# Outlook attention, group norms and a binarised depthwise convolution block

A Trainium2 kernel in raw Bass, and a series of changes to it. Each change is traced through the code, then its result is given.

The kernel pipelines 32 images through five calls of `body` forms, where `s1` loads, normalises and forms softmax weights for one image, `s2` applies the attention to the image before it, and `cv` normalises, convolves and stores the one before that. Each body has 64 slots, and the table `AT` places most pieces of work in slots; a piece placed at 64 or later runs in the next body. Logits go from TensorE through PSUM into `att[h]` for two halves of the windows, and `MAX`, `SUB`, `EXP`, `SUM`, `INV`, `UP` and `MUL` turn them into softmax weights scaled by 4096, which are split into two fp16 parts and restacked by DMA. The compute engines count their pieces on semaphores, most skipped pieces included, and `upto` and `done` compute most of the values that waiting engines need.

## The inputs

The reference program's inputs, by name, type and shape:

~~~text
x: float32 [32, 56, 56, 96]
L0_conv_W_v: float32 [96, 96]
L0_conv_W_a: float32 [96, 972]
L0_conv_b_a: float32 [972]
L0_conv_W_o: float32 [96, 96]
L0_conv_b_o: float32 [96]
L1_conv_w: float32 [3, 3, 96, 1]
~~~

## The kernel

This version passes the check below.

~~~python
import concourse.bass as bass
from concourse import mybir
from contextlib import ExitStack
BATCH, SIDE, CH = 32, 56, 96
HEADS, DIM, TAPS = 12, 8, 3
GROUP = 3
WIN = SIDE // 2
GRID = WIN + 1
PIX = SIDE * SIDE
PAD_P = SIDE + 2
PAD_V = SIDE + 3
TP, TT = 112, PIX // 112
HALF = WIN // 2
UNIT = HALF * WIN
ROWS = (HALF + 1, HALF)
PIX0 = (0, SIDE // 2 - 1)
PIXN = (SIDE // 2 + 2, SIDE // 2 + 1)
V_ROWS = 2 * (HALF - 1) + 5
KK = TAPS * TAPS
QN = KK * HEADS
PN = TAPS * HEADS
SCALE = float(DIM) ** -0.5
AXIS = {
    0: [(0, [(0, 1, 0)]), (1, [(0, 1, 1)]), (2, [(0, 1, 2)])],
    1: [(0, [(0, 2, 0)]), (1, [(0, 2, 1)]), (2, [(0, 2, 2), (1, 0, 0)]), (3, [(1, 0, 1)]), (4, [(1, 0, 2)])],
}
CLASSES = [(1, 1), (1, 0), (0, 1), (0, 0)]
TERMS = [(c, rv, cv, [(r, cols[0], TAPS if len(cols) == 2 else cols[0][1]) for r in rows])
         for c, (pr, pc) in enumerate(CLASSES) for rv, rows in AXIS[pr] for cv, cols in AXIS[pc]]
SLOTS = len(TERMS) // 2
LAST = [max(n for n, t in enumerate(TERMS) if t[0] == c) // 2 for c in range(4)]
BODY = 2 * SLOTS
LAG = 3
PRODUCTS = 4
V_CUTS = ((0, 8, 16, 23, 30), (0, 8, 15, 22, 29))
PARTS = 2
STACKED = PARTS * (TAPS + 1) * HEADS
SELS = TAPS + 1
PART_UP = 4096.0
V, LOG, IN, OUT, GA, GB = "values", "logits", "in", "out", "mean", "variance"
MAX, SUM, INV = "maximum", "sum", "inverse"
SUB, MUL, LOW = "less the maximum", "times the inverse", "second part"
EXP, UP, HIGH = "exponential", "scaled up", "first part"
AT = {
    "not pre": (0, 3, 8, 9, 10, 14, 15, 16, 22, 28, 33, 39, 46, 51, 54),
    V: ((27, 30, 33, 33), (62, 63, 65, 67)),
    LOG: ((19, 19, 21, 21, 21, 22, 22, 23, 23), (39, 39, 42, 43, 48, 48, 48, 51, 53)),
    IN: (5, 7, 7, 8, 9, 10, 10),
    OUT: (55, 56, 56, 57, 59, 59, 60),
    GA: (13, 5),
    GB: (17, 10),
    "gn scale": (15, 9),
    "squares": (13, 7),
    "pooled": (9, 34),
    "pool normed": (17, 37),
    MAX: ((24, 24, 27, 27), (56, 57, 57, 58)),
    SUB: ((26, 27, 28, 29, 30, 30, 32, 33, 34), (58, 59, 59, 62, 64, 64, 64, 65, 66)),
    EXP: ((33, 36, 37), (64, 65, 67)),
    SUM: ((36, 37, 38, 39), (70, 71, 73, 73)),
    INV: ((41, 43), (74, 75)),
    UP: ((42,), (76,)),
    MUL: ((44, 44, 45, 46, 47, 47, 48, 48, 49), (75, 76, 77, 78, 78, 79, 82, 83, 84)),
    HIGH: ((47, 48, 49), (81, 83, 86)),
    LOW: ((48, 49, 51, 51, 52, 52, 53, 54, 54), (81, 81, 84, 84, 85, 87, 88, 88, 88)),
    "normed": (18, 33),
    "start x1": 4,
    "start acc": 1,
    "rimmed": 10,
    "centred": (12, 14, 15),
    "taps": (14, 17, 18, 18, 19, 20, 20, 21, 25, 29, 30, 31, 32, 34, 35, 45, 48, 48, 48, 50, 50, 52, 53, 53),
}
PRE = [g for g in range(BODY)
       if TERMS[2 * (g % SLOTS)][0] == TERMS[2 * (g % SLOTS) + 1][0] and g not in AT["not pre"]]
CUTS = (0, 19, 38, SIDE)
TAP_N = 3 * (KK - 1)
assert len(AT["taps"]) == TAP_N
def pieces(*kinds):
    return sorted([(at % BODY, at // BODY, kind, h, n) for kind in kinds for h in range(2)
                   for n, at in enumerate(AT[kind][h])], key=lambda p: p[0])
USES = sorted(pieces(V, LOG) + [(at, 0, kind, g, 0) for kind in (GA, GB) for g, at in enumerate(AT[kind])]
              + [(at, 0, kind, 0, n) for kind in (IN, OUT) for n, at in enumerate(AT[kind])], key=lambda p: p[0])
assert len(USES) % 2 == 0
SOFT = pieces(MAX, SUM, INV)
FINE = pieces(SUB, MUL, LOW)
SMOOTH = pieces(EXP, UP, HIGH)
def done(listed, home, *what):
    n = next(n for n, p in enumerate(listed) if p[2:] == what)
    return upto(len(listed), home + listed[n][1], n + 1)
def upto(per_body, i, n):
    return (i + 1) * per_body + n
def build_program(nc, x, W_v, W_a, b_a, W_o, b_o, w_conv, ident, group, select, out):
    F32, F16 = mybir.dt.float32, mybir.dt.float16
    ALU, ACT, AX = mybir.AluOpType, mybir.ActivationFunctionType, mybir.AxisListType
    ctx = ExitStack()
    with ctx:
        def sb(name, shape, dt=F32):
            return ctx.enter_context(nc.sbuf_tensor(name, shape, dt))
        def sem(name):
            return ctx.enter_context(nc.semaphore(name))
        idn = sb("idn", [TP, TP])
        grp = sb("grp", [CH, CH])
        sel = sb("sel", [STACKED, SELS, CH], F16)
        wv = sb("wv", [CH, CH])
        wo = sb("wo", [CH, CH])
        wa = sb("wa", [CH, KK, KK, HEADS])
        ba = sb("ba", [QN, KK])
        bo = sb("bo", [CH, 1])
        wc = sb("wc", [CH, KK])
        sg = sb("sg", [CH, KK])
        sg2 = sb("sg2", [CH, KK])
        half_neg = sb("half_neg", [CH, 1])
        eps = sb("eps", [CH, 1])
        quarter = sb("quarter", [CH, 1])
        one = sb("one", [CH, 1])
        centre = sb("centre", [CH, 3])
        tok_in = sb("tok_in", [TP, TT, CH])
        tok_out = sb("tok_out", [TP, 2, 4, CH])
        X0 = sb("X0", [CH, PIX])
        XN = sb("XN", [CH, PIXN[0], SIDE])
        X1 = sb("X1", [CH, SIDE, SIDE])
        ACC = sb("ACC", [CH, SIDE, SIDE])
        XP = sb("XP", [CH, PAD_P, PAD_P])
        VAL = [sb(f"VAL{h}", [CH, V_ROWS, PAD_V]) for h in range(2)]
        pc = sb("pc", [CH, PIXN[0], WIN])
        pooled = sb("pooled", [CH, ROWS[0], WIN])
        att = [sb(f"att{h}", [QN, KK, ROWS[h] * WIN]) for h in range(2)]
        top = [sb(f"top{h}", [QN, ROWS[h] * WIN]) for h in range(2)]
        parts = [sb(f"part{p}", [QN, KK, ROWS[0], GRID], F16) for p in range(PARTS)]
        stack = [sb(f"stack{h}", [STACKED, TAPS, KK, HALF + 1, GRID], F16) for h in range(2)]
        prod = sb("prod", [CH, PRODUCTS, 2, UNIT])
        sums = sb("sums", [CH, 2, 7])
        squares = sb("squares", [CH, 2, 2])
        spill = sb("spill", [CH, 7])
        nmean = sb("nmean", [CH, 2])
        gvar = sb("gvar", [CH, 2])
        gve = sb("gve", [CH, 2])
        rstd = sb("rstd", [CH, 2])
        rstd_4 = sb("rstd_4", [CH, 1])
        shift = sb("shift", [CH, 2])
        bc = [ctx.enter_context(nc.psum_tensor(f"bc{b}", [128, 2, 512], F32)) for b in range(2)]
        acc = [ctx.enter_context(nc.psum_tensor(f"acc{b}", [128, 512], F32)) for b in range(2)]
        side = [ctx.enter_context(nc.psum_tensor(f"side{b}", [128, 512], F32)) for b in range(2)]
        weights_in = sem("weights_in")
        weights_up = sem("weights_up")
        pads_zero = sem("pads_zero")
        rims_zero = sem("rims_zero")
        bcast_full = sem("bcast_full")
        prod_ready = sem("prod_ready")
        summed = sem("summed")
        y_added = sem("y_added")
        side_full = sem("side_full")
        side_read = sem("side_read")
        xn_ready = sem("xn_ready")
        pool_step = sem("pool_step")
        pool_normed = sem("pool_normed")
        soft_step = sem("soft_step")
        fine_step = sem("fine_step")
        smooth_step = sem("smooth_step")
        pre_added = sem("pre_added")
        stacked = [sem(f"stacked{h}") for h in range(2)]
        gn_square = sem("gn_square")
        gn_scale = sem("gn_scale")
        acc_init = sem("acc_init")
        x1_init = sem("x1_init")
        xp_ready = sem("xp_ready")
        centred = sem("centred")
        tapped = sem("tapped")
        x_in = sem("x_in")
        y_out = [sem(f"y_out{b}") for b in range(2)]
        N_W = 8 + KK
        N_PADS = 4 + 2 + PARTS
        RESTACK = 16 * 4 * PARTS * TAPS // 2
        x_v = x.rearrange("b h w c -> b (h w) c").rearrange("b (p t) c -> b p t c", t=TT)
        out_v = out.rearrange("b h w c -> b (h w) c").rearrange("b (p t) c -> b p t c", t=TT)
        X0t = X0[:, :].rearrange("c (p t) -> c t p", t=TT)
        ACCf = ACC[:, :, :].rearrange("c h w -> c (h w)")
        ACCt = ACCf.rearrange("c (p t) -> c t p", t=TT)
        X0i = X0[:, :].rearrange("c (h w) -> c h w", w=SIDE)
        wa_in = X1[:, :, :].rearrange("c h w -> c (h w)")[:, 0:KK * QN]
        sel_in = ACCf[0:STACKED, 0:SELS * CH].rearrange("r (s c) -> r s c", c=CH)
        def a4(h):
            return att[h][:, :, :].rearrange("r k (i j) -> r k i j", j=WIN)
        def use_on(use, s1, s2, cv):
            _, late, kind, which, _ = use
            if kind == OUT or (kind in (GA, GB) and which == 1):
                return cv
            return s2 if late else s1
        def chunks(kind, g):
            return 1 if g else (7 if kind == GA else 2)
        def store_no(i, k):
            return 16 * ((4 - k % 2) * (i - 1) + k // 2 + 1)
        def until(eng, sm, value):
            if not isinstance(value, int) or value > 0:
                eng.wait_ge(sm, value)
        def skip(eng, sm, n=1):
            eng.drain().then_inc(sm, n)
        def steps(eng, body):
            body(-1, True, False, False)
            body(0, True, True, False)
            with eng.Fori(1, BATCH - 1) as i:
                body(i, True, True, True)
            body(BATCH - 1, False, True, True)
            body(BATCH, False, False, True)
        block = ctx.enter_context(nc.Block())
        @block.sync
        def _(sp):
            for dst, src in ((idn[:, :], ident), (grp[:, :], group), (wv[:, :], W_v), (wo[:, :], W_o),
                             (bo[:, :], b_o.rearrange("(c o) -> c o", o=1)),
                             (wa_in, W_a)):
                sp.dma_start(dst, src).then_inc(weights_in, 16)
            sp.dma_start(sel_in, select).then_inc(weights_in, 16)
            ba_v = b_a.rearrange("(n q k) -> q n k", n=HEADS, q=KK)
            for q in range(KK):
                sp.dma_start(ba[q * HEADS:(q + 1) * HEADS, :], ba_v[q]).then_inc(weights_in, 16)
            sp.dma_start(wc[:, :], w_conv).then_inc(weights_in, 16)
            for b in range(2):
                sp.sem_inc(y_out[b], 16)
            def restack(home, h):
                for p, (sm, listed, last) in enumerate(((smooth_step, SMOOTH, (HIGH, h, 2)),
                                                        (fine_step, FINE, (LOW, h, KK - 1)))):
                    until(sp, sm, done(listed, home, *last))
                    for q in range(TAPS):
                        sp.dma_start(stack[h][p * PN:(p + 1) * PN, q, :, 0:ROWS[h], :],
                                     parts[p][q * PN:(q + 1) * PN, :, 0:ROWS[h], :]).then_inc(stacked[h], 16)
                        row = PARTS * PN + p * HEADS
                        n = ROWS[h] * GRID - 1
                        sp.dma_start(
                            stack[h][row:row + HEADS, q].rearrange("r (a b) i j -> r a b (i j)", b=TAPS)[:, :, 2, 0:n],
                            parts[p][q * PN:q * PN + HEADS].rearrange("r (a b) i j -> r a b (i j)", b=TAPS)[:, :, 0, 1:n + 1],
                        ).then_inc(stacked[h], 16)
            def body(i, s1, s2, cv):
                if s1:
                    until(sp, side_full, done(USES, i - 1, IN, 0, 6))
                    sp.dma_start(tok_in[:, :, :], x_v[i + 1]).then_inc(x_in, 16)
                if not s2 and not cv:
                    sp.wait_ge(rims_zero, 2)
                if s2:
                    restack(i - 1, 1)
                if s1:
                    restack(i, 0)
            steps(sp, body)
            for b in range(2):
                sp.wait_ge(y_out[b], store_no(BATCH + 1, b))
        @block.gpsimd
        def _(pool):
            nc.gpsimd.memset(half_neg[:, :], -0.5).then_inc(pads_zero, 1)
            nc.gpsimd.memset(quarter[:, :], 0.25).then_inc(pads_zero, 1)
            nc.gpsimd.memset(one[:, :], 1.0).then_inc(pads_zero, 1)
            nc.gpsimd.memset(eps[:, :], 1e-5).then_inc(pads_zero, 1)
            for h in range(2):
                nc.gpsimd.memset(VAL[h][:, :, :], 0.0).then_inc(pads_zero, 1)
            for p in range(PARTS):
                nc.gpsimd.memset(parts[p][:, :, :, :], 0.0).then_inc(pads_zero, 1)
            pool.wait_ge(pads_zero, N_PADS)
            pool.wait_ge(weights_up, 8)
            def pooling(i, h):
                n = 0 if h == 0 else 2
                until(pool, side_read, done(USES, i, IN, 0, 6))
                until(pool, pool_step, upto(4, i, n))
                r0 = 2 * (HALF if h else 0)
                nr = 2 * min(ROWS[h], WIN)
                xv = X0i[:, r0:r0 + nr, :].rearrange("c r (w two) -> c r w two", two=2)
                nc.gpsimd.tensor_tensor(pc[:, 0:nr, :], xv[:, :, :, 0], xv[:, :, :, 1],
                                        ALU.add).then_inc(pool_step, 1)
                until(pool, pool_step, upto(4, i, n + 1))
                until(pool, side_full, done(USES, i if h else i - 1, LOG, 1 - h, KK - 1))
                pv = pc[:, 0:nr, :].rearrange("c (r two) w -> c r two w", two=2)
                nc.gpsimd.tensor_tensor(pooled[:, 0:ROWS[h], :], pv[:, :, 0, :], pv[:, :, 1, :],
                                        ALU.add).then_inc(pool_step, 1)
            def fine(home, what, h, k):
                if what == SUB:
                    if k == 0:
                        until(pool, soft_step, done(SOFT, home, MAX, h, 3))
                    nc.gpsimd.tensor_tensor(att[h][:, k, :], att[h][:, k, :], top[h][:, :],
                                            ALU.subtract).then_inc(fine_step, 1)
                elif what == MUL:
                    if k == 0:
                        until(pool, smooth_step, done(SMOOTH, home, UP, h, 0))
                    nc.gpsimd.tensor_tensor(att[h][:, k, :], att[h][:, k, :], top[h][:, :],
                                            ALU.mult).then_inc(fine_step, 1)
                else:
                    until(pool, smooth_step, done(SMOOTH, home, HIGH, h, k // 3))
                    low, high = (parts[p][:, k, 0:ROWS[h], 0:WIN] for p in (1, 0))
                    nc.gpsimd.tensor_tensor(low, a4(h)[:, k], high,
                                            ALU.subtract).then_inc(fine_step, 1)
            def pre_add(i, g):
                until(pool, prod_ready, upto(BODY, i, g + 1))
                p = prod[:, g % PRODUCTS, :, :]
                nc.gpsimd.tensor_tensor(p[:, 0, :], p[:, 0, :], p[:, 1, :], ALU.add).then_inc(pre_added, 1)
            def norm_scale(i, g):
                n = 0 if g else 6
                c = slice(g, g + 1)
                until(pool, side_read, done(USES, i, GB, g, 0))
                nc.gpsimd.tensor_tensor(gve[:, c], eps[:, :], gvar[:, c], ALU.subtract).then_inc(gn_scale, 1)
                until(pool, gn_scale, upto(10, i, n + 1))
                nc.gpsimd.tensor_tensor(rstd[:, c], gve[:, c], half_neg[:, :], ALU.pow).then_inc(gn_scale, 1)
                until(pool, gn_scale, upto(10, i, n + 2))
                nc.gpsimd.tensor_tensor(shift[:, c], nmean[:, c], rstd[:, c], ALU.mult).then_inc(gn_scale, 1)
                if g:
                    s = sg[:, KK // 2:KK // 2 + 1]
                    nc.gpsimd.tensor_tensor(centre[:, 0:1], s, rstd[:, c], ALU.mult).then_inc(gn_scale, 1)
                    until(pool, gn_scale, upto(10, i, n + 4))
                    nc.gpsimd.tensor_tensor(centre[:, 1:2], centre[:, 0:1], one[:, :], ALU.add).then_inc(gn_scale, 1)
                    nc.gpsimd.tensor_tensor(centre[:, 2:3], s, shift[:, c], ALU.mult).then_inc(gn_scale, 1)
                else:
                    nc.gpsimd.tensor_tensor(rstd_4[:, :], rstd[:, c], quarter[:, :], ALU.mult).then_inc(gn_scale, 1)
            def body(i, s1, s2, cv):
                for g in range(BODY):
                    h, s = divmod(g, SLOTS)
                    if g in PRE:
                        if s2:
                            pre_add(i, g)
                        elif g == PRE[0]:
                            skip(pool, pre_added, len(PRE))
                    for at, late, *what in FINE:
                        if at == g:
                            if s2 if late else s1:
                                fine(i - late, *what)
                            else:
                                skip(pool, fine_step)
                    for at, do, sm, n, which in ((AT["gn scale"][1], lambda: norm_scale(i, 1), gn_scale, 6, cv),
                                                 (AT["gn scale"][0], lambda: norm_scale(i, 0), gn_scale, 4, s1),
                                                 (AT["pooled"][0], lambda: pooling(i, 0), pool_step, 2, s1),
                                                 (AT["pooled"][1], lambda: pooling(i, 1), pool_step, 2, s1)):
                        if at == g:
                            if which:
                                do()
                            else:
                                skip(pool, sm, n)
            steps(pool, body)
        @block.scalar
        def _(act):
            act.wait_ge(weights_in, 16 * N_W)
            def read_use(i, n, late, kind, which, k):
                bank = side[n % 2]
                until(act, side_full, upto(len(USES), i, n + 1))
                if kind == V:
                    h = which
                    r0, r1 = V_CUTS[h][k], V_CUTS[h][k + 1]
                    if k == 0:
                        until(act, prod_ready, upto(BODY, i - late, BODY if h else SLOTS))
                    top_row = 1 - h
                    ins = nc.scalar.activation(
                        VAL[h][:, top_row + r0:top_row + r1, 1:1 + SIDE],
                        bank[0:CH, 0:(r1 - r0) * SIDE].rearrange("c (r w) -> c r w", w=SIDE), ACT.Identity)
                elif kind == LOG:
                    h, cols = which, ROWS[which] * WIN
                    until(act, fine_step, done(FINE, i - 1, LOW, h, k))
                    ins = nc.scalar.activation(att[h][:, k, :], bank[0:QN, 0:cols],
                                               ACT.Identity, bias=ba[:, k:k + 1])
                elif kind == IN:
                    if k == 0:
                        until(act, x1_init, upto(1, i, 1))
                        until(act, pool_step, upto(4, i, 0))
                    ins = nc.scalar.activation(X0t[:, 4 * k:4 * k + 4, :],
                                               bank[0:CH, 0:4 * TP].rearrange("c (t p) -> c t p", t=4), ACT.Identity,
                                               accum_out=sums[:, 0, k:k + 1])
                elif kind == OUT:
                    act.wait_ge(y_out[k % 2], store_no(i, k))
                    ins = nc.scalar.activation(tok_out[:, k % 2, :, :],
                                               bank[0:TP, 0:4 * CH].rearrange("p (t c) -> p t c", t=4), ACT.Identity)
                else:
                    g = which
                    n_in = chunks(kind, g)
                    ins = nc.scalar.activation(spill[:, 0:n_in], bank[0:CH, 0:n_in], ACT.Identity,
                                               accum_out=(nmean if kind == GA else gvar)[:, g:g + 1])
                ins.then_inc(side_read, 1)
            def store(i, k):
                until(act, side_read, done(USES, i, OUT, 0, k))
                act.dma_start(out_v[i - 1, :, 4 * k:4 * k + 4, :], tok_out[:, k % 2, :, :]).then_inc(y_out[k % 2], 16)
            def smooth(home, what, h, n):
                if what == EXP:
                    a = att[h][:, 3 * n:3 * n + 3, :]
                    until(act, fine_step, done(FINE, home, SUB, h, 3 * n + 2))
                    ins = nc.scalar.activation(a, a, ACT.Exp, scale=SCALE)
                elif what == UP:
                    until(act, soft_step, done(SOFT, home, INV, h, 1))
                    ins = nc.scalar.activation(top[h][:, :], top[h][:, :], ACT.Identity, scale=PART_UP)
                else:
                    until(act, fine_step, done(FINE, home, MUL, h, 3 * n + 2))
                    if n == 0:
                        until(act, stacked[1 - h], RESTACK * (home + 1 + h))
                        until(act, bcast_full, upto(BODY, home, BODY if h else SLOTS))
                    ins = nc.scalar.activation(parts[0][:, 3 * n:3 * n + 3, 0:ROWS[h], 0:WIN], a4(h)[:, 3 * n:3 * n + 3],
                                               ACT.Identity)
                ins.then_inc(smooth_step, 1)
            def normed(i, h):
                if h == 0:
                    until(act, gn_scale, upto(10, i, 10))
                until(act, side_read, done(USES, i if h else i - 1, V, 1 - h, 3))
                rows = slice(PIX0[h], PIX0[h] + PIXN[h])
                nc.scalar.activation(XN[:, 0:PIXN[h], :], X0i[:, rows, :], ACT.Identity,
                                     bias=shift[:, 0:1], scale=rstd[:, 0:1]).then_inc(xn_ready, 1)
            def pool_norm(i, h):
                until(act, gn_scale, upto(10, i, 10))
                until(act, pool_step, upto(4, i, 2 * h + 2))
                p = pooled[:, 0:ROWS[h], :]
                nc.scalar.activation(p, p, ACT.Identity, bias=shift[:, 0:1],
                                     scale=rstd_4[:, :]).then_inc(pool_normed, 1)
            def start_acc(i):
                until(act, y_added, upto(8, i, 0))
                nc.scalar.activation(ACC[:, :, :], X1[:, :, :], ACT.Identity,
                                     accum_out=sums[:, 1, 0:1]).then_inc(acc_init, 1)
            def square_1(i):
                until(act, side_read, done(USES, i, GA, 1, 0))
                until(act, tapped, upto(TAP_N, i, 0))
                nc.scalar.activation(XP[:, 1:1 + SIDE, 1:1 + SIDE], ACC[:, :, :], ACT.Square, bias=nmean[:, 1:2],
                                     accum_out=squares[:, 1, 0:1]).then_inc(gn_square, 1)
            def square_0(i, n):
                if n == 0:
                    until(act, side_read, done(USES, i, GA, 0, 0))
                    until(act, side_read, done(USES, i - 1, V, 1, 3))
                else:
                    until(act, gn_square, upto(3, i, 2))
                rows = slice(n * WIN, (n + 1) * WIN)
                nc.scalar.activation(XN[:, 0:WIN, :], X0i[:, rows, :], ACT.Square, bias=nmean[:, 0:1],
                                     accum_out=squares[:, 0, n:n + 1]).then_inc(gn_square, 1)
            def start_x1(i):
                until(act, acc_init, upto(1, i, 1))
                until(act, side_read, done(USES, i - 1, IN, 0, 6))
                nc.scalar.activation(X1[:, :, :], X0i, ACT.Identity, bias=bo[:, 0:1]).then_inc(x1_init, 1)
            def rimmed(i):
                until(act, gn_scale, upto(10, i, 3))
                nc.scalar.activation(XP[:, 1:1 + SIDE, 1:1 + SIDE], ACC[:, :, :], ACT.Identity,
                                     bias=shift[:, 1:2], scale=rstd[:, 1:2]).then_inc(xp_ready, 1)
            def centre_tap(i, part):
                until(act, gn_scale, upto(10, i, 6))
                until(act, xp_ready, upto(1, i, 1))
                a = ACC[:, CUTS[part]:CUTS[part + 1], :]
                nc.scalar.activation(a, a, ACT.Identity, bias=centre[:, 2:3], scale=centre[:, 1:2]).then_inc(centred, 1)
            def body(i, s1, s2, cv):
                more = [(at, smooth, (i - late, *what), smooth_step, s2 if late else s1) for at, late, *what in SMOOTH]
                more += [(AT["squares"][0], square_0, (i, n), gn_square, s1) for n in range(2)]
                more += [(AT["start acc"], start_acc, (i,), acc_init, cv), (AT["start x1"], start_x1, (i,), x1_init, s2),
                        (AT["squares"][1], square_1, (i,), gn_square, cv),
                         *((at, centre_tap, (i, n), centred, cv) for n, at in enumerate(AT["centred"])),
                         (AT["rimmed"], rimmed, (i,), xp_ready, cv),
                         *((AT["pool normed"][h], pool_norm, (i, h), pool_normed, s1) for h in range(2))]
                more += [(AT["normed"][h], normed, (i, h), xn_ready, s1) for h in range(2)]
                for g in range(BODY):
                    if g == AT[V][0][0] and not s2 and not cv:
                        act.wait_ge(pads_zero, N_PADS)
                    for n, use in enumerate(USES):
                        if use[0] == g:
                            if use_on(use, s1, s2, cv):
                                read_use(i, n, *use[1:])
                            else:
                                skip(act, side_read)
                            if use[2] == OUT and cv:
                                store(i, use[4])
                    for at, do, what, sm, on in more:
                        if at == g:
                            if on:
                                do(*what)
                            else:
                                skip(act, sm)
            steps(act, body)
        @block.vector
        def _(dve):
            dve.wait_ge(weights_in, 16 * N_W)
            nc.vector.tensor_copy(wa[:, :, :, :], wa_in.rearrange("c (n q k) -> c k q n", n=HEADS, q=KK)).then_inc(
                weights_up, 1)
            nc.vector.tensor_copy(sel[:, :, :], sel_in).then_inc(weights_up, 1)
            nc.vector.tensor_scalar(wc[:, :], wc[:, :], -1.0, 1.0, ALU.max, ALU.min).then_inc(weights_up, 1)
            dve.wait_ge(weights_up, 3)
            nc.vector.tensor_scalar(sg[:, :], wc[:, :], 0.0, None, ALU.is_gt).then_inc(weights_up, 1)
            nc.vector.tensor_scalar(sg2[:, :], wc[:, :], 0.0, None, ALU.is_lt).then_inc(weights_up, 1)
            dve.wait_ge(weights_up, 5)
            nc.vector.tensor_tensor(sg[:, :], sg[:, :], sg2[:, :], ALU.subtract).then_inc(weights_up, 1)
            dve.wait_ge(weights_up, 6)
            nc.vector.tensor_tensor(sg[:, :], sg[:, :], wc[:, :], ALU.subtract).then_inc(weights_up, 1)
            dve.wait_ge(weights_up, 7)
            nc.vector.tensor_tensor(sg[:, :], sg[:, :], wc[:, :], ALU.add).then_inc(weights_up, 1)
            for h in range(2):
                nc.vector.memset(stack[h][:, :, :, :, :], 0.0).then_inc(rims_zero, 1)
            nc.vector.memset(XP[:, :, :], 0.0).then_inc(rims_zero, 1)
            dve.wait_ge(weights_up, 8)
            def product(i, g):
                h, s = divmod(g, SLOTS)
                if s == 0:
                    until(dve, side_read, done(USES, i - 1, V, h, 3))
                (_, r0, c0, _), (_, r1, c1, _) = TERMS[2 * s:2 * s + 2]
                v0 = VAL[h][:, r0:r0 + 2 * HALF - 1:2, c0:c0 + 2 * WIN - 1:2]
                v = bass.AP(v0.tensor, v0.offset, [v0.ap[0], [(r1 - r0) * PAD_V + c1 - c0, 2], *v0.ap[1:]])
                until(dve, bcast_full, upto(BODY, i, g + 1))
                until(dve, summed, upto(BODY, i, g + 1 - PRODUCTS))
                b = bc[g % 2][0:CH, :, 0:UNIT].rearrange("c a (i j) -> c a i j", j=WIN)
                nc.vector.tensor_tensor(prod[:, g % PRODUCTS, :, :].rearrange("c a (i j) -> c a i j", j=WIN),
                                        b, v, ALU.mult).then_inc(prod_ready, 1)
            def add_class(i, h, c):
                until(dve, summed, upto(BODY, i, h * SLOTS + LAST[c] + 1))
                if h == 0 and c == 0:
                    until(dve, x1_init, upto(1, i, 1))
                pr, pq = CLASSES[c]
                r0 = 2 * HALF * h + pr
                xv = X1[:, r0:r0 + 2 * HALF - 1:2, pq:pq + 2 * WIN - 1:2]
                nc.vector.tensor_tensor(xv, acc[c % 2][0:CH, 0:UNIT].rearrange("c (i j) -> c i j", j=WIN), xv,
                                        ALU.add).then_inc(y_added, 1)
            def soft(home, what, h, n):
                w = ROWS[h] * WIN
                c = slice(n * w // 4, (n + 1) * w // 4)
                by_window = att[h][:, :, :].rearrange("r k n -> r n k")
                if what == MAX:
                    if n == 0:
                        until(dve, side_read, done(USES, home, LOG, h, KK - 1))
                        until(dve, fine_step, done(FINE, home - 1, MUL, h, KK - 1))
                    ins = nc.vector.tensor_reduce(top[h][:, c], by_window[:, c, :], AX.X, ALU.max)
                elif what == SUM:
                    if n == 0:
                        until(dve, smooth_step, done(SMOOTH, home, EXP, h, 2))
                    ins = nc.vector.tensor_reduce(top[h][:, c], by_window[:, c, :], AX.X, ALU.add)
                else:
                    c = slice(n * w // 2, (n + 1) * w // 2)
                    until(dve, soft_step, done(SOFT, home, SUM, h, 2 * n + 1))
                    ins = nc.vector.reciprocal(top[h][:, c], top[h][:, c])
                ins.then_inc(soft_step, 1)
            def tap(i, n):
                t, part = divmod(n, 3)
                t += t >= KK // 2
                ty, tx = divmod(t, TAPS)
                r0, r1 = CUTS[part], CUTS[part + 1]
                if n == 0:
                    until(dve, xp_ready, upto(1, i, 1))
                if n < 3:
                    until(dve, centred, upto(3, i, n + 1))
                else:
                    until(dve, tapped, upto(TAP_N, i, n - 2))
                a = ACC[:, r0:r1, :]
                nc.vector.scalar_tensor_tensor(a, XP[:, r0 + ty:r1 + ty, tx:tx + SIDE], sg[:, t:t + 1], a,
                                               ALU.mult, ALU.add).then_inc(tapped, 1)
            add_at = {min(LAST[c] + LAG + 1, SLOTS - 1): c for c in range(3)}
            def body(i, s1, s2, cv):
                plan = [(at, soft, (i - late, *what), soft_step, s2 if late else s1) for at, late, *what in SOFT]
                plan += [(at, tap, (i, n), tapped, cv) for n, at in enumerate(AT["taps"])]
                for g in range(BODY):
                    h, s = divmod(g, SLOTS)
                    if s2:
                        product(i, g)
                    elif s == 0 and s1:
                        skip(dve, prod_ready, SLOTS)
                        skip(dve, y_added, 4)
                    if s2 and s in add_at:
                        add_class(i, h, add_at[s])
                    if s == LAG - 1 and (s2 if h else cv):
                        add_class(i if h else i - 1, 1 - h, 3)
                    for at, do, what, sm, on in plan:
                        if at == g:
                            if on:
                                do(*what)
                            else:
                                skip(dve, sm)
            steps(dve, body)
        @block.tensor
        def _(pe):
            pe.wait_ge(weights_in, 16 * N_W)
            pe.wait_ge(weights_up, 2)
            def fill_use(i, n, late, kind, which, k):
                bank = side[n % 2]
                until(pe, side_read, upto(len(USES), i, n - 1))
                if kind == V:
                    h = which
                    r0, r1 = V_CUTS[h][k], V_CUTS[h][k + 1]
                    if k == 0:
                        until(pe, xn_ready, upto(2, i - late, h + 1))
                    last = nc.tensor.matmul(bank[0:CH, 0:(r1 - r0) * SIDE], wv[:, :], XN[:, r0:r1, :],
                                            start=True, stop=True)
                elif kind == LOG:
                    h = which
                    if k == 0:
                        until(pe, pool_normed, upto(2, i, h + 1))
                    last = nc.tensor.matmul(bank[0:QN, 0:ROWS[h] * WIN], wa[:, k, :, :],
                                            pooled[:, 0:ROWS[h], :], start=True, stop=True)
                elif kind == IN:
                    if k == 0:
                        until(pe, x_in, 16 * (i + 2))
                    for t in range(4):
                        last = nc.tensor.transpose(bank[0:CH, t * TP:(t + 1) * TP], tok_in[:, 4 * k + t, :], idn[:, :])
                elif kind == OUT:
                    if k == 0:
                        until(pe, tapped, upto(TAP_N, i, TAP_N))
                    for t in range(4):
                        last = nc.tensor.transpose(bank[0:TP, t * CH:(t + 1) * CH], ACCt[:, 4 * k + t, :],
                                                   idn[0:CH, 0:CH])
                else:
                    g = which
                    if kind == GB:
                        until(pe, gn_square, upto(3, i, 1 if g else 3))
                    elif g:
                        until(pe, acc_init, upto(1, i, 1))
                    else:
                        until(pe, side_read, done(USES, i, IN, 0, 6))
                    src = (sums if kind == GA else squares)[:, g, 0:chunks(kind, g)]
                    last = nc.tensor.matmul(bank[0:CH, 0:chunks(kind, g)], grp[:, :], src, start=True, stop=True)
                last.then_inc(side_full, 1)
            def broadcast(i, g):
                h, s = divmod(g, SLOTS)
                if s == 0:
                    until(pe, stacked[h], RESTACK * (i + 1))
                until(pe, prod_ready, upto(BODY, i, g - 1))
                for a in range(2):
                    _, _, _, who = TERMS[2 * s + a]
                    for n, ((si, qi, ki), (sj, qj, kj), which) in enumerate(who):
                        last = nc.tensor.matmul(
                            bc[g % 2][0:CH, a, 0:UNIT], sel[:, which, :],
                            stack[h][:, qi, ki * TAPS + kj, si:si + HALF, sj:sj + WIN],
                            start=(n == 0), stop=(n == len(who) - 1))
                last.then_inc(bcast_full, 1)
            def add_up(i, g):
                h, s = divmod(g, SLOTS)
                if g in PRE:
                    until(pe, pre_added, upto(len(PRE), i, PRE.index(g) + 1))
                else:
                    until(pe, prod_ready, upto(BODY, i, g + 1))
                for a in range(1 if g in PRE else 2):
                    t = 2 * s + a
                    c = TERMS[t][0]
                    first = t == 0 or TERMS[t - 1][0] != c
                    if first:
                        until(pe, y_added, upto(8, i, 4 * h + c - 1))
                    last = nc.tensor.matmul(acc[c % 2][0:CH, 0:UNIT], wo[:, :], prod[:, g % PRODUCTS, a, :],
                                            start=first, stop=s == LAST[c] and (
                                                g in PRE or t == 2 * s + 1 or TERMS[t + 1][0] != c))
                last.then_inc(summed, 1)
            def body(i, s1, s2, cv):
                for g in range(BODY):
                    h, s = divmod(g, SLOTS)
                    if s2:
                        broadcast(i, g)
                        if g >= LAG:
                            add_up(i, g - LAG)
                    elif s1 and s == 0:
                        skip(pe, bcast_full, SLOTS)
                        skip(pe, summed, SLOTS)
                    if g < LAG and cv:
                        add_up(i - 1, BODY + g - LAG)
                    for n, use in enumerate(USES):
                        if use[0] == g:
                            if use_on(use, s1, s2, cv):
                                fill_use(i, n, *use[1:])
                            else:
                                skip(pe, side_full)
            steps(pe, body)
_INS = ["x", "L0_conv_W_v", "L0_conv_W_a", "L0_conv_b_a", "L0_conv_W_o", "L0_conv_b_o", "L1_conv_w"]
def kernel(**inputs):
    import numpy as np
    from concourse import bacc
    from concourse.bass_utils import run_bass_kernel_spmd
    ident = np.eye(TP, dtype=np.float32)
    chan = np.arange(CH)
    group = np.where(chan[:, None] // GROUP == chan[None, :] // GROUP, np.float32(-1.0 / (GROUP * PIX)), np.float32(0.0))
    row = np.arange(STACKED)
    shifted = row >= PARTS * PN
    head = row % HEADS == chan[:, None] // DIM
    column = np.where(shifted, TAPS, row // HEADS % TAPS)
    fed = [column == q for q in range(TAPS)] + [(column == TAPS - 1) | shifted]
    select = np.ascontiguousarray((np.stack(fed)[:, None, :] & head[None]).transpose(2, 0, 1)) * np.float32(1 / PART_UP)
    nc = bacc.Bacc("TRN2", target_bir_lowering=False, num_devices=1)
    arrays, args = {}, []
    for name in _INS:
        arrays["in_" + name] = np.ascontiguousarray(inputs[name])
    arrays["in_L1_conv_w"] = np.ascontiguousarray(np.asarray(inputs["L1_conv_w"]).reshape(KK, CH).T)
    arrays["ident"], arrays["group"], arrays["select"] = ident, group, select
    for name, a in arrays.items():
        args.append(nc.dram_tensor(name, a.shape, mybir.dt.from_np(a.dtype), kind="ExternalInput").ap())
    args.append(nc.dram_tensor("out", (BATCH, SIDE, SIDE, CH), mybir.dt.float32, kind="ExternalOutput").ap())
    build_program(nc, *args)
    r = run_bass_kernel_spmd(nc, [arrays], core_ids=[0])
    return r.results[0]["out"]
~~~

## The check

Each version is built for the chip and then run in the instruction-level simulator with its race detector on. The run must end, and the outputs must be finite and agree with the reference within bounds. A version can fail by a data race (a PSUM bank conflict among them), a semaphore race, a deadlock, NaN or inf, wrong values, a read of memory that it has not written, or a refusal by the build. The simulator fills memory that was never written with NaN and refuses most reads of bytes that still belong to an earlier tile.

## Change 1, to the kernel above

~~~diff
--- before.py
+++ after.py
@@ -54,7 +54,7 @@
     "pooled": (9, 34),
     "pool normed": (17, 37),
     MAX: ((24, 24, 27, 27), (56, 57, 57, 58)),
-    SUB: ((26, 27, 28, 29, 30, 30, 32, 33, 34), (58, 59, 59, 62, 64, 64, 64, 65, 66)),
+    SUB: ((26, 27, 28), (58, 59, 59)),
     EXP: ((33, 36, 37), (64, 65, 67)),
     SUM: ((36, 37, 38, 39), (70, 71, 73, 73)),
     INV: ((41, 43), (74, 75)),
@@ -81,7 +81,8 @@
               + [(at, 0, kind, 0, n) for kind in (IN, OUT) for n, at in enumerate(AT[kind])], key=lambda p: p[0])
 assert len(USES) % 2 == 0
 SOFT = pieces(MAX, SUM, INV)
-FINE = pieces(SUB, MUL, LOW)
+SUBS = pieces(SUB)
+FINE = pieces(MUL, LOW)
 SMOOTH = pieces(EXP, UP, HIGH)
 def done(listed, home, *what):
     n = next(n for n, p in enumerate(listed) if p[2:] == what)
@@ -156,6 +157,7 @@
         soft_step = sem("soft_step")
         fine_step = sem("fine_step")
         smooth_step = sem("smooth_step")
+        subbed = [sem(f"subbed{h}") for h in range(2)]
         pre_added = sem("pre_added")
         stacked = [sem(f"stacked{h}") for h in range(2)]
         gn_square = sem("gn_square")
@@ -268,12 +270,7 @@
                 nc.gpsimd.tensor_tensor(pooled[:, 0:ROWS[h], :], pv[:, :, 0, :], pv[:, :, 1, :],
                                         ALU.add).then_inc(pool_step, 1)
             def fine(home, what, h, k):
-                if what == SUB:
-                    if k == 0:
-                        until(pool, soft_step, done(SOFT, home, MAX, h, 3))
-                    nc.gpsimd.tensor_tensor(att[h][:, k, :], att[h][:, k, :], top[h][:, :],
-                                            ALU.subtract).then_inc(fine_step, 1)
-                elif what == MUL:
+                if what == MUL:
                     if k == 0:
                         until(pool, smooth_step, done(SMOOTH, home, UP, h, 0))
                     nc.gpsimd.tensor_tensor(att[h][:, k, :], att[h][:, k, :], top[h][:, :],
@@ -283,6 +280,12 @@
                     low, high = (parts[p][:, k, 0:ROWS[h], 0:WIN] for p in (1, 0))
                     nc.gpsimd.tensor_tensor(low, a4(h)[:, k], high,
                                             ALU.subtract).then_inc(fine_step, 1)
+            def subtract(home, h, n):
+                if n == 0:
+                    until(pool, soft_step, done(SOFT, home, MAX, h, 3))
+                a, t = att[h][:, 3 * n:3 * n + 3, :], top[h][:, :]
+                t3 = bass.AP(t.tensor, t.offset, [t.ap[0], [0, 3], t.ap[1]])
+                nc.gpsimd.dma_start(a, t3, accum_op=ALU.add).then_inc(subbed[h], 16)
             def pre_add(i, g):
                 until(pool, prod_ready, upto(BODY, i, g + 1))
                 p = prod[:, g % PRODUCTS, :, :]
@@ -312,6 +315,12 @@
                             pre_add(i, g)
                         elif g == PRE[0]:
                             skip(pool, pre_added, len(PRE))
+                    for at, late, _, h, n in SUBS:
+                        if at == g:
+                            if s2 if late else s1:
+                                subtract(i - late, h, n)
+                            else:
+                                pool.sem_inc(subbed[h], 16)
                     for at, late, *what in FINE:
                         if at == g:
                             if s2 if late else s1:
@@ -371,7 +380,8 @@
             def smooth(home, what, h, n):
                 if what == EXP:
                     a = att[h][:, 3 * n:3 * n + 3, :]
-                    until(act, fine_step, done(FINE, home, SUB, h, 3 * n + 2))
+                    late = AT[SUB][h][n] // BODY
+                    until(act, subbed[h], upto(48, home + late, 16 * (n + 1)))
                     ins = nc.scalar.activation(a, a, ACT.Exp, scale=SCALE)
                 elif what == UP:
                     until(act, soft_step, done(SOFT, home, INV, h, 1))
@@ -504,7 +514,7 @@
                     if n == 0:
                         until(dve, side_read, done(USES, home, LOG, h, KK - 1))
                         until(dve, fine_step, done(FINE, home - 1, MUL, h, KK - 1))
-                    ins = nc.vector.tensor_reduce(top[h][:, c], by_window[:, c, :], AX.X, ALU.max)
+                    ins = nc.vector.tensor_reduce(top[h][:, c], by_window[:, c, :], AX.X, ALU.max, negate=True)
                 elif what == SUM:
                     if n == 0:
                         until(dve, smooth_step, done(SMOOTH, home, EXP, h, 2))
~~~

The change replaces the nine per-tap subtractions of each half on GpSimd by three accumulating DMAs that add a negated maximum from `top[h]` into `att[h]`, counted on `subbed[h]`. Two things are to be checked: whether each `EXP` wait on `subbed[h]` implies that the DMA for its own three taps has landed in full, and whether `top[h]` keeps the negated maximum until every DMA has read it.

`subtract` issues the half-0 DMAs at slots 26, 27 and 28. Only the one with `n == 0` follows a wait, nothing waits between them, and each ends in `.then_inc(subbed[h], 16)`. In `body(-1, True, False, False)` the `EXP` pieces wait for `upto(48, -1, 16 * (n + 1))`, which is 16, 32 and 48.

The Trainium skill's page "DMA: Bandwidth & Descriptors" states that a GpSimd DMA makes each of 16 SDMA engines post its own +1, and that DMAs in flight on one semaphore fill each other's counts. Once six engines have finished all three DMAs, `subbed[0]` stands at 18 while ten engines may still owe their increments for taps 0 to 2. The wait for 16 is therefore met by increments of the DMA with `n` 2 as well as of the one with `n` 0, and `EXP` 0 races with its own input.

`top[h]` is next written by `SUM`, whose first piece waits for `EXP` 2. That piece waits for 48, all that the three DMAs give, so every read of the negated maximum has ended. This place holds; the first one is a semaphore race.

Verdict: it fails with a semaphore race.

Result: the version failed with a semaphore race.

~~~text
SemaphoreRace: Activation (I-1084) waits for semaphore $116 subbed0 >= 16, which can be met by Pool (I-236) (incremented it to 16) and also by Pool (I-238) (incremented it to 48): on hardware the wait may pass after either.
~~~

## Change 2, to the kernel above

~~~diff
--- before.py
+++ after.py
@@ -54,7 +54,7 @@
     "pooled": (9, 34),
     "pool normed": (17, 37),
     MAX: ((24, 24, 27, 27), (56, 57, 57, 58)),
-    SUB: ((26, 27, 28, 29, 30, 30, 32, 33, 34), (58, 59, 59, 62, 64, 64, 64, 65, 66)),
+    SUB: ((26, 27, 28), (58, 59, 59)),
     EXP: ((33, 36, 37), (64, 65, 67)),
     SUM: ((36, 37, 38, 39), (70, 71, 73, 73)),
     INV: ((41, 43), (74, 75)),
@@ -81,7 +81,8 @@
               + [(at, 0, kind, 0, n) for kind in (IN, OUT) for n, at in enumerate(AT[kind])], key=lambda p: p[0])
 assert len(USES) % 2 == 0
 SOFT = pieces(MAX, SUM, INV)
-FINE = pieces(SUB, MUL, LOW)
+SUBS = pieces(SUB)
+FINE = pieces(MUL, LOW)
 SMOOTH = pieces(EXP, UP, HIGH)
 def done(listed, home, *what):
     n = next(n for n, p in enumerate(listed) if p[2:] == what)
@@ -156,6 +157,8 @@
         soft_step = sem("soft_step")
         fine_step = sem("fine_step")
         smooth_step = sem("smooth_step")
+        max_seen = sem("max_seen")
+        subbed = [[sem(f"subbed{h}{n}") for n in range(3)] for h in range(2)]
         pre_added = sem("pre_added")
         stacked = [sem(f"stacked{h}") for h in range(2)]
         gn_square = sem("gn_square")
@@ -268,12 +271,7 @@
                 nc.gpsimd.tensor_tensor(pooled[:, 0:ROWS[h], :], pv[:, :, 0, :], pv[:, :, 1, :],
                                         ALU.add).then_inc(pool_step, 1)
             def fine(home, what, h, k):
-                if what == SUB:
-                    if k == 0:
-                        until(pool, soft_step, done(SOFT, home, MAX, h, 3))
-                    nc.gpsimd.tensor_tensor(att[h][:, k, :], att[h][:, k, :], top[h][:, :],
-                                            ALU.subtract).then_inc(fine_step, 1)
-                elif what == MUL:
+                if what == MUL:
                     if k == 0:
                         until(pool, smooth_step, done(SMOOTH, home, UP, h, 0))
                     nc.gpsimd.tensor_tensor(att[h][:, k, :], att[h][:, k, :], top[h][:, :],
@@ -283,6 +281,13 @@
                     low, high = (parts[p][:, k, 0:ROWS[h], 0:WIN] for p in (1, 0))
                     nc.gpsimd.tensor_tensor(low, a4(h)[:, k], high,
                                             ALU.subtract).then_inc(fine_step, 1)
+            def subtract(home, h, n):
+                if n == 0:
+                    until(pool, soft_step, done(SOFT, home, MAX, h, 3))
+                    pool.sem_inc(max_seen, 1)
+                a, t = att[h][:, 3 * n:3 * n + 3, :], top[h][:, :]
+                t3 = bass.AP(t.tensor, t.offset, [t.ap[0], [0, 3], t.ap[1]])
+                nc.gpsimd.dma_start(a, t3, accum_op=ALU.add).then_inc(subbed[h][n], 16)
             def pre_add(i, g):
                 until(pool, prod_ready, upto(BODY, i, g + 1))
                 p = prod[:, g % PRODUCTS, :, :]
@@ -312,6 +317,10 @@
                             pre_add(i, g)
                         elif g == PRE[0]:
                             skip(pool, pre_added, len(PRE))
+                    for at, late, _, h, n in SUBS:
+                        if at == g:
+                            if s2 if late else s1:
+                                subtract(i - late, h, n)
                     for at, late, *what in FINE:
                         if at == g:
                             if s2 if late else s1:
@@ -371,7 +380,7 @@
             def smooth(home, what, h, n):
                 if what == EXP:
                     a = att[h][:, 3 * n:3 * n + 3, :]
-                    until(act, fine_step, done(FINE, home, SUB, h, 3 * n + 2))
+                    until(act, subbed[h][n], upto(16, home, 16))
                     ins = nc.scalar.activation(a, a, ACT.Exp, scale=SCALE)
                 elif what == UP:
                     until(act, soft_step, done(SOFT, home, INV, h, 1))
~~~

The change replaces the per-tap subtractions by three accumulating DMAs per half, each with its own `subbed[h][n]`, and leaves the `MAX` reduction as it was. Two things are to be checked: whether adding the un-negated `top[h]` to `att[h]` leaves the softmax finite and equal to the reference, and whether the `EXP` wait on `subbed[h][n]` counts exactly the DMAs issued up to `home`.

`MAX` writes the plain maximum m, and each DMA adds it, so `EXP` computes exp(`SCALE` * (a + m)). `SUM` adds the nine results, and `INV`, `UP` and `MUL` divide by that sum. The factor exp(`SCALE` * m) stands in numerator and sum and cancels. With `SCALE` 0.354 and a ≤ m, `EXP` and the sum of nine overflow fp32 only for m above 122, and `UP` only for m below -113. A logit is 96 products of `wa` with means of four group-normalised pixels, values of order one, plus a bias; either takes weights averaging near 1.2 with all signs aligned. For weights well below that the softmax stays finite and, up to rounding, equal.

All `AT[SUB]` entries are below 64, so each `subbed[h][n]` gets one DMA in each of the 32 bodies with `s1`, homes -1 to 30. The wait `upto(16, home, 16)` is 16 at home -1 and 512 at home 30, which are the totals issued by then.

The next DMA of a pair follows the next `MAX`, which waits for this home's `MUL`, which follows this `EXP`. One DMA is in flight per semaphore, so the full 16 proves that its own taps have landed. `SUM` rewrites `top[h]` after `EXP` 2, which stands behind `EXP` 0 and 1 on the Scalar queue, so all three DMAs have read it by then.

Verdict: it passes the check.

Result: the version passed the check.

## Change 3, on top of change 2

~~~diff
--- before.py
+++ after.py
@@ -158,7 +158,7 @@
         fine_step = sem("fine_step")
         smooth_step = sem("smooth_step")
         max_seen = sem("max_seen")
-        subbed = [[sem(f"subbed{h}{n}") for n in range(3)] for h in range(2)]
+        subbed = [sem(f"subbed{h}") for h in range(2)]
         pre_added = sem("pre_added")
         stacked = [sem(f"stacked{h}") for h in range(2)]
         gn_square = sem("gn_square")
@@ -287,7 +287,7 @@
                     pool.sem_inc(max_seen, 1)
                 a, t = att[h][:, 3 * n:3 * n + 3, :], top[h][:, :]
                 t3 = bass.AP(t.tensor, t.offset, [t.ap[0], [0, 3], t.ap[1]])
-                nc.gpsimd.dma_start(a, t3, accum_op=ALU.add).then_inc(subbed[h][n], 16)
+                nc.gpsimd.dma_start(a, t3, accum_op=ALU.add).then_inc(subbed[h], 16)
             def pre_add(i, g):
                 until(pool, prod_ready, upto(BODY, i, g + 1))
                 p = prod[:, g % PRODUCTS, :, :]
@@ -321,6 +321,8 @@
                         if at == g:
                             if s2 if late else s1:
                                 subtract(i - late, h, n)
+                            else:
+                                pool.sem_inc(subbed[h], 16)
                     for at, late, *what in FINE:
                         if at == g:
                             if s2 if late else s1:
@@ -380,7 +382,8 @@
             def smooth(home, what, h, n):
                 if what == EXP:
                     a = att[h][:, 3 * n:3 * n + 3, :]
-                    until(act, subbed[h][n], upto(16, home, 16))
+                    late = AT[SUB][h][n] // BODY
+                    until(act, subbed[h], upto(48, home + late, 16 * (n + 1)))
                     ins = nc.scalar.activation(a, a, ACT.Exp, scale=SCALE)
                 elif what == UP:
                     until(act, soft_step, done(SOFT, home, INV, h, 1))
@@ -513,7 +516,7 @@
                     if n == 0:
                         until(dve, side_read, done(USES, home, LOG, h, KK - 1))
                         until(dve, fine_step, done(FINE, home - 1, MUL, h, KK - 1))
-                    ins = nc.vector.tensor_reduce(top[h][:, c], by_window[:, c, :], AX.X, ALU.max)
+                    ins = nc.vector.tensor_reduce(top[h][:, c], by_window[:, c, :], AX.X, ALU.max, negate=True)
                 elif what == SUM:
                     if n == 0:
                         until(dve, smooth_step, done(SMOOTH, home, EXP, h, 2))
~~~

The change merges the three semaphores of each half into one `subbed[h]`, adds an increment for skipped pieces, and negates the `MAX` result. Two things are to be checked: whether the thresholds from `upto(48, home + late, 16 * (n + 1))` match the increments issued in every body, and whether reaching one proves that the DMA writing the taps `EXP` reads has completed.

Every body with `s1` raises each `subbed[h]` by 48: three DMAs of 16. The `AT[SUB]` entries 26, 27, 28, 58, 59 and 59 are below 64, so `late` is 0 and the thresholds are `48 * (home + 1)` plus 16, 32 and 48. In the first body they are 16, 32 and 48, against 48 issued. The totals match.

At slots 26, 27 and 28 GpSimd issues the three half-0 DMAs, and only the first follows a wait. The Trainium skill's page "DMA: Bandwidth & Descriptors" states that all 16 SDMA engines post a +1 for a GpSimd DMA and finish independently. Five engines through all three DMAs and a sixth through the first give 16, while ten engines may not yet have finished taps 0 to 2.

So `EXP` piece 0's wait for 16 is met by increments of the last DMA as well as of the first, and does not prove its taps complete. Of the three values only 48 proves anything, for piece 2. `EXP` works in place, so a late accumulate would also write over its results: a semaphore race.

Verdict: it fails with a semaphore race.

Result: the version failed with a semaphore race.

~~~text
SemaphoreRace: Activation (I-1090) waits for semaphore $117 subbed0 >= 16, which can be met by Pool (I-237) (incremented it to 16) and also by Pool (I-239) (incremented it to 48): on hardware the wait may pass after either.
~~~

## Change 4, to the kernel above

~~~diff
--- before.py
+++ after.py
@@ -268,12 +268,7 @@
                 nc.gpsimd.tensor_tensor(pooled[:, 0:ROWS[h], :], pv[:, :, 0, :], pv[:, :, 1, :],
                                         ALU.add).then_inc(pool_step, 1)
             def fine(home, what, h, k):
-                if what == SUB:
-                    if k == 0:
-                        until(pool, soft_step, done(SOFT, home, MAX, h, 3))
-                    nc.gpsimd.tensor_tensor(att[h][:, k, :], att[h][:, k, :], top[h][:, :],
-                                            ALU.subtract).then_inc(fine_step, 1)
-                elif what == MUL:
+                if what == MUL:
                     if k == 0:
                         until(pool, smooth_step, done(SMOOTH, home, UP, h, 0))
                     nc.gpsimd.tensor_tensor(att[h][:, k, :], att[h][:, k, :], top[h][:, :],
~~~

The change deletes the `SUB` branch of `fine` and leaves `FINE`, `AT[SUB]` and the `EXP` wait as they were. Two things are to be checked: whether the `SUB` pieces still listed in `FINE` lead `fine` to the operation their place in the schedule needs, and whether every `smooth_step` wait that GpSimd meets can be satisfied without work queued behind it on GpSimd.

`FINE` is still `pieces(SUB, MUL, LOW)`, 54 pieces a body, so `fine` still receives `SUB`. With its branch gone, `SUB` fails `what == MUL` and falls into the `else`, which waits for `HIGH` and writes `parts[1]` as `att[h]` less the high part. That is not the subtraction of `top[h]`. This wrong operation is a fault too, but the wait ahead of it is met first.

In `body(-1, True, False, False)` the 23 late pieces at slots 0 to 24 are skipped and leave `fine_step` at 23; seven skipped pieces leave `smooth_step` at 7. At slot 26 GpSimd takes `SUB` piece 0 of half 0 and waits for `done(SMOOTH, -1, HIGH, 0, 0)`, which is 12: three `EXP`, one `UP` and one `HIGH` beyond 7.

The Scalar engine's `EXP` piece 0 at slot 33 waits for `done(FINE, -1, SUB, 0, 2)`, which is 26, and the missing three are the half-0 `SUB` pieces 0, 1 and 2 on GpSimd. `HIGH`, at slot 47, stands behind that `EXP`. GpSimd waits for the Scalar engine and the Scalar engine for GpSimd, while VectorE's `SUM` waits for `smooth_step` 10. The circle is closed.

Verdict: it deadlocks.

Result: the version deadlocked.

~~~text
DeadlockException: Deadlock detected!
simulate(): machine quiescent with 59 timeline(s) still parked — deadlock:
  core 0 I-1194: parked on SemWait { wait: SyncWait { sync_type: semaphore, id: 114, ant_name: Some("fine_step"), wait_mode: sem_ge_imm, wait_value: Some(26), wait_reg: None }, receive_overhead_ns: 8 }
  core 0 I-1196: parked on DeviceAcquire { device: Engine { engine: Activation, component: WAIT_STAGE }, role: OTHER, parts: DeviceParts { mask: 65535, mode: 0 } }
  core 0 I-1198: parked on DeviceAcquire { device: Engine { engine: Activation, component: WAIT_STAGE }, role: OTHER, parts: DeviceParts { mask: 65535, mode: 0 } }
  core 0 I-1200: parked on DeviceAcquire { device: Engine { engine: Activation, component: WAIT_STAGE }, role: OTHER, parts: DeviceParts { mask: 65535, mode: 0 } }
[cut]
~~~
